# A change to a kernel

A Trainium2 kernel in raw Bass. Each change is traced through the code before it is run; then its result is given, and at the end why.

## The inputs

From the reference program:

~~~python
kernel_name = 'mk_gnn_preln_d1_gnn_r8_5683ff'
_drawn_inputs = setup_inputs
def setup_inputs(seed: int=0):
    np.random.seed(seed)
    _w = jnp.asarray
    def _rec_inputs():
        import jax
        import jax.numpy as jnp
        _gk = jax.random.key(seed)
        x = -8.776e-05 + 1 * jax.random.normal(jax.random.fold_in(_gk, 1), (1250, 512), jnp.float32)
        src = jax.random.randint(jax.random.fold_in(_gk, 2), (40000,), 0, 1250, jnp.int32)
        dst = jnp.minimum((1250 * jax.random.uniform(jax.random.fold_in(_gk, 3), (40000,)) ** 2.0).astype(jnp.int32), 9999)
        _o = jnp.argsort(dst, stable=True)
        src = src[_o]
        dst = dst[_o]
        return (x, src, dst)
    x, src, dst = _rec_inputs()
    def _L0_gnn_setup():
        import jax, jax.numpy as jnp
        import numpy as np
        N_NODES = 1250
        N_EDGES = 20000
        D_FEAT = 512
        OUT_CH = 512
        key = jax.random.key(seed)
        k1, k2, k3, k4 = jax.random.split(key, 4)
        x = jax.random.normal(k1, (N_NODES, D_FEAT), dtype=jnp.float32)
        edge_index = jax.random.randint(k2, (N_EDGES, 2), 0, N_NODES, dtype=jnp.int64)
        W = jax.random.normal(k3, (OUT_CH, 2 * D_FEAT), dtype=jnp.float32) / np.sqrt(2 * D_FEAT)
        b = jax.random.normal(k4, (OUT_CH,), dtype=jnp.float32) * 0.01
        return {'x': x, 'edge_index': edge_index, 'num_local_nodes': N_NODES, 'W': W, 'b': b}
    _L0_gnn_all = _L0_gnn_setup()
    _L0_gnn_in = {k: v for k, v in _L0_gnn_all.items() if k in ('W', 'b')}
    del _L0_gnn_all
    return {'x': x, 'src': src, 'dst': dst, 'L0_gnn_W': _L0_gnn_in['W'], 'L0_gnn_b': _L0_gnn_in['b']}
def setup_inputs(seed=0):
    import zlib
    import numpy as np
    out = dict(_drawn_inputs(seed))
    spreads = {}
    factors = {'L0_gnn_b': 4.142}
    for name, (base, spread) in spreads.items():
        noise = np.random.default_rng([zlib.crc32(name.encode()), seed]).standard_normal(out[name].shape)
        drawn = base * np.exp(spread * noise) if base else spread * noise
        out[name] = jnp.asarray(drawn.astype(out[name].dtype))
    for name, factor in factors.items():
        out[name] = (out[name] * factor).astype(out[name].dtype)
    return out
~~~

## The kernel

This version passes the check below.

~~~python
from contextlib import ExitStack
import concourse.bass as bass
from concourse import mybir
ALU = mybir.AluOpType
ACT = mybir.ActivationFunctionType
F32 = mybir.dt.float32
F16 = mybir.dt.float16
F32R = mybir.dt.float32r
I32 = mybir.dt.int32
P = 128
EPS = 1e-5
GROUP = 2
def bass_gnn_edge_messages(nc, x, src, dst, wt, bias, out):
    N, D = x.shape
    (E,) = src.shape
    KC = D // P
    NB = -(-N // P)
    LAST = N - (NB - 1) * P
    EP = max(p for p in range(1, P + 1) if E % p == 0)
    EC = E // EP
    GS = GROUP * P
    NG = (E + NB * (GS - 1)) // GS
    NT = NG * GROUP
    assert NT <= 512 and EC % NB == 0 and D == 512
    B = 8
    BATCHES = EC // B
    RB = 5
    EARLY = 2
    PAIRS = (NB - EARLY) // 2
    BPT = BATCHES // PAIRS
    FIRST = BPT // 4 * 2
    RG = 6
    RM = 4
    WG = 2
    T = 12
    TURNS = NG // T
    GATHER_AHEAD = 2
    EVEN_LAG = 2
    ODD_LAG = 1
    SPLIT_LAG = 2
    SUM_LAG = 3
    ADD_LAG = 4
    assert GROUP == 2 and T % RG == 0 and T % RM == 0 and RG % WG == 0 and NG % WG == 0 and 2 * RM <= 2 * KC
    assert (NB - EARLY) % 2 == 0 and BATCHES % PAIRS == 0 and BPT % RB == 0
    v_rows = nc.dram_tensor("v_rows", [N, D], F32, kind="Internal").ap()
    with ExitStack() as ctx:
        def sb(name, shape, dt):
            return ctx.enter_context(nc.sbuf_tensor(name, shape, dt))
        def sem(name):
            return ctx.enter_context(nc.semaphore(name))
        bank = [ctx.enter_context(nc.psum_tensor(f"bank{i}", [P, 512], F32)) for i in range(8)]
        acc = sb("acc", [P, NB, D], F32)
        w_sb = sb("w_sb", [P, 2 * KC, D], F32)
        b_sb = sb("b_sb", [P, D], F32)
        iota1 = sb("iota1", [P, P], F32)
        iota16 = sb("iota16", [P, NT], F16)
        pcol = sb("pcol", [P, 1], F32)
        ident = sb("ident", [P, P], F32)
        earlier = sb("earlier", [P, P], F32)
        ones = sb("ones", [P, EC], F32)
        zeros = sb("zeros", [EP, P], F16)
        iota_b = sb("iota_b", [P, P, B], F16)
        group_no = sb("group_no", [P, NG], F32)
        eps_col = sb("eps_col", [P, 1], F32)
        src_i = sb("src_i", [EP, EC], I32)
        dst_i = sb("dst_i", [EP, EC], I32)
        tmp_i = sb("tmp_i", [EP, EC], I32)
        blk_i = sb("blk_i", [EP, EC], I32)
        blk_f = sb("blk_f", [EP, EC], F32)
        node1 = sb("node1", [EP, EC], F32)
        dst_h = sb("dst_h", [EP, EC], F16)
        cnt = sb("cnt", [EP, NB], F32)
        pos = sb("pos", [EP, EC], F32)
        pos_i = sb("pos_i", [EP, EC], I32)
        pos_lo = sb("pos_lo", [EP, EC], F16)
        pos_hi = sb("pos_hi", [EP, EC], F32)
        tot_i = sb("tot_i", [P, NB], I32)
        ngr_i = sb("ngr_i", [P, NB], I32)
        ngr = sb("ngr", [P, NB], F32)
        g_end = sb("g_end", [P, NB], F32)
        g_start = sb("g_start", [P, NB], F32)
        off = sb("off", [P, NB], F32)
        gb_f = sb("gb_f", [P, NG], F32)
        gb_i = sb("gb_i", [1, NG], I32)
        end_i = sb("end_i", [1, NB], I32)
        stats = sb("stats", [P, NB, 6], F32)
        mv = sb("mv", [P, NB, 2], F32)
        std = sb("std", [P, NB], F32)
        rstd = sb("rstd", [P, NB], F32)
        nmr = sb("nmr", [P, NB], F32)
        h = sb("h", [P, 2, D], F32)
        hT = sb("hT", [P, 2, D], F32)
        v_out = sb("v_out", [P, 2, D], F32)
        u_f = sb("u_f", [P, 2, D], F32)
        u2 = sb("u2", [P, 2, NB, D], F32R)
        hot_lo = sb("hot_lo", [EP, RB, P, B], F16)
        hot_lo_d = sb("hot_lo_d", [EP, RB, P, B], F16)
        hot_lo_s = sb("hot_lo_s", [EP, RB, B, P], F16)
        slot_dst = sb("slot_dst", [P, NT], I32)
        slot_node1 = sb("slot_node1", [P, NT], F32)
        window = sb("window", [P, RG * GROUP], I32)
        ident_r = sb("ident_r", [P, P], F32R)
        hot = sb("hot", [P, RG, GROUP, P], F32R)
        hotT = sb("hotT", [P, 2, GROUP, P], F32R)
        ring = sb("ring", [P, max(RG * GROUP * D * 4, RB * B * NT * 2, 2 * NB * EC * 4) // 4], F32)
        v_t = ring[:, 0:RG * GROUP * D].rearrange("p (r t d) -> p r t d", t=GROUP, d=D)
        msg_high = sb("msg_high", [P, RM, D], F32R)
        msg_low = sb("msg_low", [P, RM, D], F32R)
        pre, msg = w_sb[:, 0:RM, :], w_sb[:, RM:2 * RM, :]
        flat = ring[0:EP, :]
        in_blk, running = (flat[:, n * NB * EC:(n + 1) * NB * EC].rearrange("p (b c) -> p b c", b=NB)
                           for n in range(2))
        hot_hi = flat.bitcast(F16)[:, 0:RB * B * NT].rearrange("p (m c t) -> p m c t", m=RB, c=B)
        place_d, place_s = bank[0], bank[1]
        ps_hT, ps_cnt = bank[2], bank[3]
        ps_u, ps_v = bank[4:6], bank[6:8]
        ps_spread = bank[0:4]
        ps_hotT = [bank[i] for i in (4, 5)]
        ps_agg = [bank[i] for i in (6, 7)]
        src_in, dst_in, b_in = sem("src_in"), sem("dst_in"), sem("b_in")
        w_in = [sem(f"w_in{i}") for i in range(2)]
        x_in = [sem(f"x_in{i}") for i in range(2)]
        rest_zero = sem("rest_zero")
        first_consts, consts = sem("first_consts"), sem("consts")
        masks = sem("masks")
        dve_step = sem("dve_step")
        counted, summed = sem("counted"), sem("summed")
        mv_ready, std_ready, norm_ready = sem("mv_ready"), sem("std_ready"), sem("norm_ready")
        h_ready, hT_done, hT_ready = sem("h_ready"), sem("hT_done"), sem("hT_ready")
        u_done, v_done = sem("u_done"), sem("v_done")
        u_biased, u_high, u_low = sem("u_biased"), sem("u_high"), sem("u_low")
        v_copied = sem("v_copied")
        v_stored = [sem(f"v_stored{i}") for i in range(2)]
        room = sem("room")
        lo_ready, operands_d, operands_s = sem("lo_ready"), sem("operands_d"), sem("operands_s")
        dst_table, nodes_ready, groups_ready = sem("dst_table"), sem("nodes_ready"), sem("groups_ready")
        window_ready = sem("window_ready")
        v_landed = [[sem(f"v_landed{r}_{t}") for t in range(GROUP)] for r in range(RG)]
        hot_ready, hotT_done, hotT_ready = sem("hot_ready"), sem("hotT_done"), sem("hotT_ready")
        spread = [sem(f"spread{t}") for t in range(GROUP)]
        u_placed, pre_ready = sem("u_placed"), sem("pre_ready")
        msg_ready = [sem(f"msg_ready{t}") for t in range(GROUP)]
        split_ready = sem("split_ready")
        gathers_let = sem("gathers_let")
        summed_groups, added = sem("summed_groups"), sem("added")
        out_stored = sem("out_stored")
        def nth(i, j):
            return i * T + j
        def nth_in_place(i, j):
            return i * (T // RG) + j // RG + 1
        def exists(i, j):
            return not isinstance(i, int) or 0 <= nth(i, j) < NG
        def at_least(i, j, n):
            return not isinstance(i, int) or nth(i, j) >= n
        def turns(eng, step, steps):
            for j in range(T):
                step(0, j)
            with eng.Fori(1, TURNS) as i:
                for j in range(T):
                    step(i, j)
            for k in range(TURNS * T, steps):
                step(k // T, k % T)
        def is_block(g):
            return not isinstance(g, int) or g < NB
        def prepare_turns(eng, block_work, batch, ahead=False, between=None):
            def turn(o):
                for par in range(2):
                    own = range(FIRST) if par == 0 else range(FIRST, BPT)
                    if ahead:
                        block_work(o * 2 + EARLY + par, par, o)
                    for m in own:
                        batch(o * BPT + m, m % RB)
                        if m == own[1] and not ahead:
                            block_work(o * 2 + EARLY + par, par, o)
            with eng.Fori(0, PAIRS - 1) as o:
                turn(o)
            if between is not None:
                between()
            turn(PAIRS - 1)
        block = ctx.enter_context(nc.Block())
        @block.sync
        def _(sp):
            sp.dma_start(acc[:, 0:EARLY, :], x[0:EARLY * P, :].rearrange("(b p) d -> p b d", p=P)).then_inc(x_in[0], 16)
            sp.dma_start(src_i[:], src.rearrange("(p c) -> p c", p=EP)).then_inc(src_in, 16)
            for part in range(2):
                sp.dma_start(w_sb[:, part * KC:(part + 1) * KC, :],
                             wt[part * D:(part + 1) * D, :].rearrange("(c p) o -> p c o", p=P)).then_inc(w_in[part], 16)
            sp.dma_start(acc[:, EARLY:NB - 1, :],
                         x[EARLY * P:(NB - 1) * P, :].rearrange("(b p) d -> p b d", p=P)).then_inc(x_in[1], 16)
            sp.wait_ge(rest_zero, 1)
            sp.dma_start(acc[0:LAST, NB - 1, :], x[(NB - 1) * P:N, :]).then_inc(x_in[1], 16)
            sp.dma_start(dst_i[:], dst.rearrange("(p c) -> p c", p=EP)).then_inc(dst_in, 16)
            sp.dma_start(b_sb[:], bias.rearrange("(a d) -> a d", a=1).to_broadcast([P, D])).then_inc(b_in, 16)
            for g in range(NB):
                rows = P if g < NB - 1 else LAST
                sp.wait_ge(v_copied, g + 1)
                sp.dma_start(v_rows[g * P:g * P + rows, :], v_out[0:rows, g % 2, :]).then_inc(v_stored[g % 2], 16)
            sp.wait_ge(groups_ready, 2)
            for g in range(NB - 1):
                end = sp.value_load(end_i[0:1, g:g + 1], min_val=1, max_val=NG)
                sp.wait_ge(added, end)
                sp.dma_start(out[g * P:(g + 1) * P, :], acc[:, g, :]).then_inc(out_stored, 16)
            sp.wait_ge(added, NG)
            sp.dma_start(out[(NB - 1) * P:N, :], acc[0:LAST, NB - 1, :]).then_inc(out_stored, 16)
            sp.wait_ge(out_stored, 16 * NB)
        @block.gpsimd
        def _(pool):
            nc.gpsimd.iota(iota1[:], pattern=[[1, P]], base=1, channel_multiplier=0,
                           allow_small_or_imprecise_dtypes=True).then_inc(first_consts, 1)
            nc.gpsimd.iota(pcol[:], pattern=[[1, 1]], base=1, channel_multiplier=1,
                           allow_small_or_imprecise_dtypes=True).then_inc(first_consts, 1)
            nc.gpsimd.memset(acc[:, NB - 1, :], 0.0).then_inc(rest_zero, 1)
            nc.gpsimd.memset(zeros[:], 0.0).then_inc(consts, 1)
            nc.gpsimd.iota(iota16[:], pattern=[[1, NT]], base=0, channel_multiplier=0,
                           allow_small_or_imprecise_dtypes=True).then_inc(consts, 1)
            nc.gpsimd.iota(iota_b[:], pattern=[[1, P], [0, B]], base=0, channel_multiplier=0,
                           allow_small_or_imprecise_dtypes=True).then_inc(consts, 1)
            nc.gpsimd.iota(group_no[:], pattern=[[1, NG]], base=0, channel_multiplier=0,
                           allow_small_or_imprecise_dtypes=True).then_inc(consts, 1)
            for g in range(NB):
                pool.wait_ge(u_high, g + 1)
                nc.gpsimd.tensor_tensor(u2[:, 1, g, :], u_f[:, g % 2, :], u2[:, 0, g, :],
                                        ALU.subtract).then_inc(u_low, 1)
            for par in range(2):
                pool.wait_ge(v_stored[par], 16 * ((NB + 1 - par) // 2))
            pool.wait_ge(window_ready, 1)
            def gather(j, t, **add):
                r = j % RG
                nc.gpsimd.indirect_dma_start(
                    out=v_t[:, r, t, :], out_offset=None, in_=v_rows,
                    in_offset=bass.IndirectOffsetOnAxis(ap=window[:, r * GROUP + t:r * GROUP + t + 1], axis=0),
                    **add).then_inc(v_landed[r][t], 16)
            for j in range(GATHER_AHEAD):
                gather(j, 1)
            def step(i, j):
                pool.wait_ge(u_placed, nth(i, j) + 1)
                pool.sem_inc(gathers_let, 1)
                gather(j, 0, compute_op=ALU.add)
                if exists(i, j + GATHER_AHEAD):
                    if at_least(i, j + GATHER_AHEAD, RG):
                        pool.wait_ge(pre_ready, nth(i, j + GATHER_AHEAD - RG) + 1)
                        pool.sem_inc(gathers_let, 1)
                    gather(j + GATHER_AHEAD, 1)
            turns(pool, step, NG)
        @block.vector
        def _(dve):
            chain = [0]
            def link(ins):
                chain[0] += 1
                ins.then_inc(dve_step, 1)
                dve.wait_ge(dve_step, chain[0])
            def statistics(first, last, part):
                dve.wait_ge(x_in[part], 16 if part == 0 else 32)
                for b in range(first, last):
                    rows = P if b < NB - 1 else LAST
                    ins = nc.vector.bn_stats(stats[0:rows, b, :], acc[0:rows, b, :])
                link(ins)
                for b in range(first, last):
                    rows = P if b < NB - 1 else LAST
                    ins = nc.vector.bn_aggr(mv[0:rows, b, :], stats[0:rows, b, :])
                ins.then_inc(mv_ready, 1)
            def norms(first, last, part):
                dve.wait_ge(std_ready, part + 1)
                link(nc.vector.reciprocal(rstd[:, first:last], std[:, first:last]))
                nc.vector.scalar_tensor_tensor(nmr[:, first:last], mv[:, first:last, 0], -1.0, rstd[:, first:last],
                                               ALU.mult, ALU.mult).then_inc(norm_ready, 1)
            def bias_u(g, par, o):
                dve.wait_ge(u_done, g + 1)
                if o is not None:
                    dve.wait_ge(u_low, g - 1)
                nc.vector.tensor_tensor(u_f[:, par, :], ps_u[par][:], b_sb[:], ALU.add).then_inc(u_biased, 1)
            nc.vector.memset(ones[:], 1.0)
            nc.vector.memset(eps_col[:], EPS)
            nc.vector.memset(mv[:, NB - 1, :], 0.0)
            dve.wait_ge(first_consts, 2)
            nc.vector.tensor_scalar(ident[:], iota1[:], pcol[:], None, ALU.is_equal)
            nc.vector.tensor_scalar(earlier[:], iota1[:], pcol[:], None, ALU.is_gt).then_inc(masks, 1)
            nc.vector.tensor_scalar(ident_r[:], iota1[:], pcol[:], None, ALU.is_equal)
            statistics(0, EARLY, 0)
            dve.wait_ge(src_in, 16)
            nc.vector.tensor_scalar(blk_i[:], src_i[:], 7, None, ALU.arith_shift_right)
            link(nc.vector.tensor_scalar(tmp_i[:], src_i[:], P - 1, None, ALU.bitwise_and))
            norms(0, EARLY, 0)
            nc.vector.tensor_scalar(node1[:], tmp_i[:], 1.0, None, ALU.add)
            link(nc.vector.tensor_copy(blk_f[:], blk_i[:]))
            for b in range(NB):
                last = nc.vector.tensor_scalar(in_blk[:, b, :], blk_f[:], float(b), None, ALU.is_equal)
            link(last)
            for b in range(NB):
                last = nc.vector.tensor_tensor_scan(running[:, b, :], ones[0:EP, 0:EC], in_blk[:, b, :],
                                                    0.0, ALU.mult, ALU.add)
            link(last)
            nc.vector.tensor_copy(cnt[:], running[:, :, EC - 1]).then_inc(counted, 1)
            dve.wait_ge(summed, 1)
            link(nc.vector.tensor_scalar(tot_i[:], ps_cnt[:, 16:16 + NB], float(GS - 1), None, ALU.add))
            link(nc.vector.tensor_scalar(ngr_i[:], tot_i[:], GS.bit_length() - 1, None, ALU.arith_shift_right))
            link(nc.vector.tensor_copy(ngr[:], ngr_i[:]))
            link(nc.vector.tensor_tensor_scan(g_end[:], ones[:, 0:NB], ngr[:], 0.0, ALU.mult, ALU.add))
            link(nc.vector.tensor_tensor(g_start[:], g_end[:], ngr[:], ALU.subtract))
            link(nc.vector.tensor_scalar(off[:], g_start[:], float(GS), -1.0, ALU.mult, ALU.add))
            link(nc.vector.tensor_tensor(off[0:EP, :], off[0:EP, :], ps_cnt[0:EP, 0:NB], ALU.add))
            statistics(EARLY, NB, 1)
            for b in range(NB):
                last = nc.vector.scalar_tensor_tensor(running[:, b, :], running[:, b, :], off[0:EP, b:b + 1],
                                                      in_blk[:, b, :], ALU.add, ALU.mult)
                if b == 0:
                    norms(EARLY, NB, 1)
                    dve.wait_ge(b_in, 16)
                    bias_u(0, 0, None)
            link(last)
            bias_u(1, 1, None)
            link(nc.vector.tensor_reduce(pos[:], running[:].rearrange("p b c -> p c b"),
                                         mybir.AxisListType.X, ALU.add))
            link(nc.vector.tensor_copy(pos_i[:], pos[:]))
            nc.vector.tensor_scalar(blk_i[:], pos_i[:], 7, None, ALU.arith_shift_right)
            link(nc.vector.tensor_scalar(tmp_i[:], pos_i[:], P - 1, None, ALU.bitwise_and))
            nc.vector.tensor_copy(pos_lo[:], tmp_i[:])
            nc.vector.tensor_copy(pos_hi[:], blk_i[:])
            dve.wait_ge(dst_in, 16)
            link(nc.vector.tensor_copy(dst_h[:], dst_i[:]))
            dve.wait_ge(consts, 4)
            def group_blocks():
                link(nc.vector.tensor_scalar(gb_f[:], group_no[:], g_end[:, 0:1], None, ALU.is_ge))
                for b in range(1, NB - 1):
                    link(nc.vector.scalar_tensor_tensor(gb_f[:], group_no[:], g_end[:, b:b + 1], gb_f[:],
                                                        ALU.is_ge, ALU.add))
                nc.vector.tensor_scalar(end_i[:], g_end[0:1, :], 1.0, None, ALU.max).then_inc(groups_ready, 1)
                nc.vector.tensor_copy(gb_i[:], gb_f[0:1, :]).then_inc(groups_ready, 1)
            def batch(m, par):
                dve.wait_ge(room, m + 1)
                cols = bass.ds(m * B, B)
                def over_slots(t):
                    return t[:, cols].rearrange("p (a c) -> p a c", a=1).to_broadcast([EP, P, B])
                nc.vector.tensor_tensor(hot_lo[:, par], iota_b[0:EP], over_slots(pos_lo),
                                        ALU.is_equal).then_inc(lo_ready, 1)
                for c in range(B):
                    nc.vector.tensor_scalar(hot_hi[:, par, c, :], iota16[0:EP, :], pos_hi[:, bass.ds(m * B + c, 1)],
                                            None, ALU.is_equal)
                dve.wait_ge(lo_ready, m + 1)
                nc.vector.tensor_tensor(hot_lo_d[:, par], hot_lo[:, par], over_slots(dst_h),
                                        ALU.mult).then_inc(operands_d, 1)
            prepare_turns(dve, bias_u, batch, between=group_blocks)
            dve.wait_ge(room, BATCHES + RB)
            nc.vector.tensor_copy(slot_node1[:], place_s[:, 0:NT]).then_inc(nodes_ready, 1)
            dve.wait_ge(nodes_ready, 1)
            def one_hots(i, j):
                if at_least(i, j, RG):
                    dve.wait_ge(summed_groups, nth(i, j - RG) + 1)
                of_slot = slot_node1[:, bass.ds(nth(i, j) * GROUP, GROUP)].rearrange("p (t a) -> p t a", a=1)
                nc.vector.tensor_tensor(hot[:, j % RG], iota1[:].rearrange("p (a n) -> p a n", a=1).to_broadcast([P, GROUP, P]),
                                        of_slot.to_broadcast([P, GROUP, P]), ALU.is_equal).then_inc(hot_ready, 1)
            one_hots(0, 0)
            one_hots(0, 1)
            def step(i, j):
                g = j - ADD_LAG
                if at_least(i, g, 0):
                    b = dve.value_load(gb_i[0:1, bass.ds(nth(i, g), 1)], min_val=0, max_val=NB - 1)
                    dve.wait_ge(summed_groups, nth(i, g) + 1)
                    if at_least(i, g, 1):
                        dve.wait_ge(added, nth(i, g))
                    a = acc[:, bass.ds(b, 1), :].rearrange("p a d -> p (a d)")
                    nc.vector.tensor_tensor(a, a, ps_agg[g % 2][:], ALU.add).then_inc(added, 1)
                if exists(i, j + 2):
                    one_hots(i, j + 2)
                if exists(i, j):
                    dve.wait_ge(v_landed[j % RG][1], 16 * nth_in_place(i, j))
                    dve.wait_ge(spread[1], nth(i, j) + 1)
                    nc.vector.tensor_tensor(pre[:, j % RM, :], v_t[:, j % RG, 1, :], ps_spread[j % 2 * GROUP + 1][:],
                                            ALU.add).then_inc(pre_ready, 1)
                g = j - SPLIT_LAG
                if exists(i, g):
                    dve.wait_ge(msg_ready[1], nth(i, g) + 1)
                    nc.vector.scalar_tensor_tensor(msg_low[:, g % RM, :], pre[:, g % RM, :], 0.0,
                                                   msg_high[:, g % RM, :], ALU.max,
                                                   ALU.subtract).then_inc(split_ready, 1)
            turns(dve, step, NG + ADD_LAG)
        @block.scalar
        def _(act):
            def normalize(g, par):
                nc.scalar.activation(h[:, par, :], acc[:, bass.ds(g, 1), :].rearrange("p a d -> p (a d)"),
                                     ACT.Relu, bias=nmr[:, bass.ds(g, 1)],
                                     scale=rstd[:, bass.ds(g, 1)]).then_inc(h_ready, 1)
            def turned_h(g, par):
                act.wait_ge(hT_done, g + 1)
                nc.scalar.copy(hT[:, par, :], ps_hT[:]).then_inc(hT_ready, 1)
            def parts(g, par, o):
                act.wait_ge(v_done, g + 1)
                if o is not None:
                    act.wait_ge(v_stored[par], 16 * (o + 1))
                nc.scalar.copy(v_out[:, par, :], ps_v[par][:]).then_inc(v_copied, 1)
                act.wait_ge(u_biased, g + 1)
                nc.scalar.copy(u2[:, 0, bass.ds(g, 1), :].rearrange("p a d -> p (a d)"),
                               u_f[:, par, :]).then_inc(u_high, 1)
            act.wait_ge(mv_ready, 1)
            nc.scalar.activation(std[:, 0:EARLY], mv[:, 0:EARLY, 1], ACT.Sqrt, bias=eps_col[:]).then_inc(std_ready, 1)
            act.wait_ge(norm_ready, 1)
            for g in range(EARLY):
                normalize(g, g)
            turned_h(0, 0)
            turned_h(1, 1)
            act.wait_ge(mv_ready, 2)
            nc.scalar.activation(std[:, EARLY:NB], mv[:, EARLY:NB, 1], ACT.Sqrt,
                                 bias=eps_col[:]).then_inc(std_ready, 1)
            act.wait_ge(norm_ready, 2)
            normalize(2, 0)
            normalize(3, 1)
            act.wait_ge(v_done, 1)
            turned_h(2, 0)
            parts(0, 0, None)
            parts(1, 1, None)
            def block_work(g, par, o):
                parts(g, par, o)
                if is_block(g + 1):
                    turned_h(g + 1, 1 - par)
                if is_block(g + 2):
                    normalize(g + 2, par)
            def batch(m, par):
                act.wait_ge(lo_ready, m + 1)
                for c in range(B):
                    ins = nc.scalar.activation(hot_lo_s[:, par, c, :], hot_lo[:, par, :, c], ACT.Copy,
                                               scale=node1[:, bass.ds(m * B + c, 1)])
                ins.then_inc(operands_s, 1)
            prepare_turns(act, block_work, batch)
            act.wait_ge(room, BATCHES + RB)
            nc.scalar.copy(window[:], place_d[:, 0:RG * GROUP]).then_inc(window_ready, 1)
            nc.scalar.copy(slot_dst[:], place_d[:, 0:NT]).then_inc(dst_table, 1)
            def turned(i, j):
                act.wait_ge(hotT_done, nth(i, j) + 1)
                nc.scalar.copy(hotT[:, j % 2].rearrange("p t n -> p (t n)"),
                               ps_hotT[j % 2][:, 0:GROUP * P]).then_inc(hotT_ready, 1)
            turned(0, 0)
            act.wait_ge(dst_table, 1)
            def step(i, j):
                if exists(i, j + 1):
                    turned(i, j + 1)
                if exists(i, j):
                    act.wait_ge(spread[0], nth(i, j) + 1)
                    nc.scalar.copy(v_t[:, j % RG, 0, :], ps_spread[j % 2 * GROUP][:]).then_inc(u_placed, 1)
                g = j - ODD_LAG
                if exists(i, g):
                    if not exists(i, j + 1):
                        act.wait_ge(summed_groups, nth(i, g - RM) + 1)
                    act.wait_ge(pre_ready, nth(i, g) + 1)
                    nc.scalar.activation(msg_high[:, g % RM, :], pre[:, g % RM, :], ACT.Relu).then_inc(msg_ready[1], 1)
                g = j - EVEN_LAG
                if exists(i, g):
                    act.wait_ge(v_landed[g % RG][0], 16 * nth_in_place(i, g))
                    nc.scalar.activation(msg[:, g % RM, :], v_t[:, g % RG, 0, :], ACT.Relu).then_inc(msg_ready[0], 1)
                    if g % WG == WG - 1 and exists(i, g + RG):
                        w = (g - WG + 1) % RG * GROUP
                        nc.scalar.copy(window[:, w:w + WG * GROUP],
                                       slot_dst[:, bass.ds(nth(i, g - WG + 1 + RG) * GROUP, WG * GROUP)])
            turns(act, step, NG + EVEN_LAG)
        @block.tensor
        def _(pe):
            def turn_h(g, par):
                pe.wait_ge(h_ready, g + 1)
                for c in range(KC):
                    last = nc.tensor.transpose(ps_hT[:, c * P:(c + 1) * P], h[:, par, c * P:(c + 1) * P], ident[:])
                last.then_inc(hT_done, 1)
            def product(g, par, o, between=None):
                pe.wait_ge(hT_ready, g + 1)
                if o is not None:
                    pe.wait_ge(u_biased, g - 1)
                else:
                    pe.wait_ge(w_in[0], 16)
                for c in range(KC):
                    last = nc.tensor.matmul(ps_u[par][:], hT[:, par, c * P:(c + 1) * P], w_sb[:, c, :],
                                            start=(c == 0), stop=(c == KC - 1))
                last.then_inc(u_done, 1)
                if between is not None:
                    between()
                if o is not None:
                    pe.wait_ge(v_copied, g - 1)
                else:
                    pe.wait_ge(w_in[1], 16)
                for c in range(KC):
                    last = nc.tensor.matmul(ps_v[par][:], hT[:, par, c * P:(c + 1) * P], w_sb[:, KC + c, :],
                                            start=(c == 0), stop=(c == KC - 1))
                last.then_inc(v_done, 1)
            pe.sem_inc(room, RB)
            pe.wait_ge(masks, 1)
            turn_h(0, 0)
            pe.wait_ge(hT_ready, 1)
            turn_h(1, 1)
            def sum_counts():
                pe.wait_ge(counted, 1)
                nc.tensor.matmul(ps_cnt[0:EP, 0:NB], earlier[0:EP, 0:EP], cnt[:], start=True, stop=True)
                nc.tensor.matmul(ps_cnt[:, 16:16 + NB], ones[0:EP, 0:P], cnt[:], start=True, stop=True).then_inc(summed, 1)
            product(0, 0, None, between=sum_counts)
            product(1, 1, None)
            turn_h(2, 0)
            pe.wait_ge(consts, 2)
            for table in (place_d, place_s):
                nc.tensor.matmul(table[:, 0:NT], zeros[:], iota16[0:EP, :], start=True, stop=False,
                                 skip_group_check=True)
            def block_work(g, par, o):
                product(g, par, o)
                if is_block(g + 1):
                    turn_h(g + 1, 1 - par)
            def batch(m, par):
                pe.wait_ge(operands_d, m + 1)
                pe.wait_ge(operands_s, m + 1)
                for c in range(B):
                    end = isinstance(m, int) and m == BATCHES - 1 and c == B - 1
                    nc.tensor.matmul(place_d[:, 0:NT], hot_lo_d[:, par, :, c], hot_hi[:, par, c, :],
                                     start=False, stop=end, skip_group_check=True)
                    last = nc.tensor.matmul(place_s[:, 0:NT], hot_lo_s[:, par, c, :], hot_hi[:, par, c, :],
                                            start=False, stop=end, skip_group_check=True)
                last.then_inc(room, 1)
            prepare_turns(pe, block_work, batch, ahead=True)
            pe.wait_ge(nodes_ready, 1)
            pe.wait_ge(groups_ready, 2)
            pe.wait_ge(u_low, NB)
            def turn_hots(i, j):
                pe.wait_ge(hot_ready, nth(i, j) + 1)
                for t in range(GROUP):
                    last = nc.tensor.matmul(ps_hotT[j % 2][:, t * P:(t + 1) * P], hot[:, j % RG, t, :], ident_r[:],
                                            start=True, stop=True)
                last.then_inc(hotT_done, 1)
            turn_hots(0, 0)
            def step(i, j):
                if exists(i, j + 1):
                    turn_hots(i, j + 1)
                if exists(i, j):
                    b = pe.value_load(gb_i[0:1, bass.ds(nth(i, j), 1)], min_val=0, max_val=NB - 1)
                    pe.wait_ge(hotT_ready, nth(i, j) + 1)
                    if not exists(i, j + 1):
                        pe.wait_ge(pre_ready, nth(i, j) - 1)
                    for t in range(GROUP):
                        for part in range(2):
                            last = nc.tensor.matmul(
                                ps_spread[j % 2 * GROUP + t][:], hotT[:, j % 2, t, :],
                                u2[:, part, bass.ds(b, 1), :].rearrange("p a d -> p (a d)"),
                                start=(part == 0), stop=(part == 1))
                        last.then_inc(spread[t], 1)
                g = j - SUM_LAG
                if at_least(i, g, 0):
                    if not exists(i, j + 1):
                        pe.wait_ge(added, nth(i, g) - 1)
                    pe.wait_ge(split_ready, nth(i, g) + 1)
                    nc.tensor.matmul(ps_agg[g % 2][:], hot[:, g % RG, 1, :], msg_high[:, g % RM, :],
                                     start=True, stop=False)
                    nc.tensor.matmul(ps_agg[g % 2][:], hot[:, g % RG, 1, :], msg_low[:, g % RM, :],
                                     start=False, stop=False)
                    pe.wait_ge(msg_ready[0], nth(i, g) + 1)
                    nc.tensor.matmul(ps_agg[g % 2][:], hot[:, g % RG, 0, :].bitcast(F32), msg[:, g % RM, :],
                                     start=False, stop=True).then_inc(summed_groups, 1)
            turns(pe, step, NG + SUM_LAG)
def kernel(**inputs):
    import numpy as np
    import concourse.bacc as bacc
    from concourse.bass_utils import run_bass_kernel_spmd
    nc = bacc.Bacc("TRN2", target_bir_lowering=False, num_devices=1)
    laid = {
        "x": np.ascontiguousarray(inputs["x"]),
        "src": np.ascontiguousarray(inputs["src"]),
        "dst": np.ascontiguousarray(inputs["dst"]),
        "wt": np.ascontiguousarray(np.asarray(inputs["L0_gnn_W"]).T),
        "bias": np.ascontiguousarray(inputs["L0_gnn_b"]),
    }
    args = {k: nc.dram_tensor(f"in_{k}", a.shape, mybir.dt.from_np(a.dtype), kind="ExternalInput").ap()
            for k, a in laid.items()}
    out = nc.dram_tensor("out_0", laid["x"].shape, F32, kind="ExternalOutput").ap()
    bass_gnn_edge_messages(nc, args["x"], args["src"], args["dst"], args["wt"], args["bias"], out)
    r = run_bass_kernel_spmd(nc, [{f"in_{k}": a for k, a in laid.items()}], core_ids=[0])
    return r.results[0]["out_0"]
~~~

## The check

Each version is built for the chip and then run in the instruction-level simulator with its race detector on. The run must end, and the outputs must be finite and agree with the reference within bounds. A version can fail by a data race, a semaphore race, a deadlock, NaN or inf, wrong values, a read of memory that it has not written, or a refusal by the build. The simulator fills memory that was never written with NaN and refuses most reads of bytes that still belong to an earlier tile. The race detector takes semaphore waits and drains, with what follows from them, as order. Queue order serves between TensorE's matmuls and transposes, except in the row-tile case below; on another engine it does not order a compute instruction's write after an earlier compute instruction's read, whatever the distance. It also counts as data races, when nothing orders them, two engines on one PSUM bank and 32-partition quadrant, reads included; two matmuls from different row tiles of one tiling mode into one bank and quadrant; and two Pool instructions in which different Q7 cores both read or both write the same 16 partitions, the cores being counted from each operand's start partition. A wait on an engine's compute instruction covers its earlier compute instructions. Most reads of SBUF or PSUM bytes last written under another tensor's name are refused, padding included.

## Change 1, to the kernel above

~~~diff
--- before.py
+++ after.py
@@ -5,6 +5,7 @@
 ACT = mybir.ActivationFunctionType
 F32 = mybir.dt.float32
 F16 = mybir.dt.float16
+BF16 = mybir.dt.bfloat16
 F32R = mybir.dt.float32r
 I32 = mybir.dt.int32
 P = 128
@@ -21,7 +22,10 @@
     GS = GROUP * P
     NG = (E + NB * (GS - 1)) // GS
     NT = NG * GROUP
-    assert NT <= 512 and EC % NB == 0 and D == 512
+    assert NT <= 512 and EC % NB == 0 and D == 512 and N <= 2048
+    FRACTION, BIAS = 23, 127
+    NODE_EXP = BIAS - P // 2
+    LOW = 10
     B = 8
     BATCHES = EC // B
     RB = 5
@@ -65,10 +69,12 @@
         src_i = sb("src_i", [EP, EC], I32)
         dst_i = sb("dst_i", [EP, EC], I32)
         tmp_i = sb("tmp_i", [EP, EC], I32)
+        dst_1024 = sb("dst_1024", [EP, EC], I32)
         blk_i = sb("blk_i", [EP, EC], I32)
         blk_f = sb("blk_f", [EP, EC], F32)
-        node1 = sb("node1", [EP, EC], F32)
-        dst_h = sb("dst_h", [EP, EC], F16)
+        node_exp = sb("node_exp", [EP, EC], I32)
+        sign = sb("sign", [EP, EC], F32)
+        dst_frac = sb("dst_frac", [EP, EC], F32)
         cnt = sb("cnt", [EP, NB], F32)
         pos = sb("pos", [EP, EC], F32)
         pos_i = sb("pos_i", [EP, EC], I32)
@@ -94,9 +100,9 @@
         u_f = sb("u_f", [P, 2, D], F32)
         u2 = sb("u2", [P, 2, NB, D], F32R)
         hot_lo = sb("hot_lo", [EP, RB, P, B], F16)
-        hot_lo_d = sb("hot_lo_d", [EP, RB, P, B], F16)
-        hot_lo_s = sb("hot_lo_s", [EP, RB, B, P], F16)
+        hot_lo_d = sb("hot_lo_d", [EP, RB, B, P], F16)
         slot_dst = sb("slot_dst", [P, NT], I32)
+        node_bits, low_bits, high_bits = (sb(n, [P, NT], I32) for n in ("node_bits", "low_bits", "high_bits"))
         slot_node1 = sb("slot_node1", [P, NT], F32)
         window = sb("window", [P, RG * GROUP], I32)
         ident_r = sb("ident_r", [P, P], F32R)
@@ -110,8 +116,8 @@
         flat = ring[0:EP, :]
         in_blk, running = (flat[:, n * NB * EC:(n + 1) * NB * EC].rearrange("p (b c) -> p b c", b=NB)
                            for n in range(2))
-        hot_hi = flat.bitcast(F16)[:, 0:RB * B * NT].rearrange("p (m c t) -> p m c t", m=RB, c=B)
-        place_d, place_s = bank[0], bank[1]
+        hot_hi = flat.bitcast(BF16)[:, 0:RB * B * NT].rearrange("p (m c t) -> p m c t", m=RB, c=B)
+        place = bank[0]
         ps_hT, ps_cnt = bank[2], bank[3]
         ps_u, ps_v = bank[4:6], bank[6:8]
         ps_spread = bank[0:4]
@@ -132,8 +138,9 @@
         v_copied = sem("v_copied")
         v_stored = [sem(f"v_stored{i}") for i in range(2)]
         room = sem("room")
-        lo_ready, operands_d, operands_s = sem("lo_ready"), sem("operands_d"), sem("operands_s")
-        dst_table, nodes_ready, groups_ready = sem("dst_table"), sem("nodes_ready"), sem("groups_ready")
+        dst_ready = sem("dst_ready")
+        lo_ready, operands_hi, operands_lo = sem("lo_ready"), sem("operands_hi"), sem("operands_lo")
+        heads_ready, tables_ready, groups_ready = sem("heads_ready"), sem("tables_ready"), sem("groups_ready")
         window_ready = sem("window_ready")
         v_landed = [[sem(f"v_landed{r}_{t}") for t in range(GROUP)] for r in range(RG)]
         hot_ready, hotT_done, hotT_ready = sem("hot_ready"), sem("hotT_done"), sem("hotT_ready")
@@ -182,6 +189,7 @@
         def _(sp):
             sp.dma_start(acc[:, 0:EARLY, :], x[0:EARLY * P, :].rearrange("(b p) d -> p b d", p=P)).then_inc(x_in[0], 16)
             sp.dma_start(src_i[:], src.rearrange("(p c) -> p c", p=EP)).then_inc(src_in, 16)
+            sp.dma_start(dst_i[:], dst.rearrange("(p c) -> p c", p=EP)).then_inc(dst_in, 16)
             for part in range(2):
                 sp.dma_start(w_sb[:, part * KC:(part + 1) * KC, :],
                              wt[part * D:(part + 1) * D, :].rearrange("(c p) o -> p c o", p=P)).then_inc(w_in[part], 16)
@@ -189,7 +197,6 @@
                          x[EARLY * P:(NB - 1) * P, :].rearrange("(b p) d -> p b d", p=P)).then_inc(x_in[1], 16)
             sp.wait_ge(rest_zero, 1)
             sp.dma_start(acc[0:LAST, NB - 1, :], x[(NB - 1) * P:N, :]).then_inc(x_in[1], 16)
-            sp.dma_start(dst_i[:], dst.rearrange("(p c) -> p c", p=EP)).then_inc(dst_in, 16)
             sp.dma_start(b_sb[:], bias.rearrange("(a d) -> a d", a=1).to_broadcast([P, D])).then_inc(b_in, 16)
             for g in range(NB):
                 rows = P if g < NB - 1 else LAST
@@ -279,9 +286,9 @@
             statistics(0, EARLY, 0)
             dve.wait_ge(src_in, 16)
             nc.vector.tensor_scalar(blk_i[:], src_i[:], 7, None, ALU.arith_shift_right)
-            link(nc.vector.tensor_scalar(tmp_i[:], src_i[:], P - 1, None, ALU.bitwise_and))
+            link(nc.vector.tensor_scalar(tmp_i[:], src_i[:], P - 1, FRACTION, ALU.bitwise_and, ALU.logical_shift_left))
             norms(0, EARLY, 0)
-            nc.vector.tensor_scalar(node1[:], tmp_i[:], 1.0, None, ALU.add)
+            nc.vector.tensor_scalar(node_exp[:], tmp_i[:], float((NODE_EXP + 1) << FRACTION), None, ALU.add)
             link(nc.vector.tensor_copy(blk_f[:], blk_i[:]))
             for b in range(NB):
                 last = nc.vector.tensor_scalar(in_blk[:, b, :], blk_f[:], float(b), None, ALU.is_equal)
@@ -291,6 +298,12 @@
                                                     0.0, ALU.mult, ALU.add)
             link(last)
             nc.vector.tensor_copy(cnt[:], running[:, :, EC - 1]).then_inc(counted, 1)
+            dve.wait_ge(dst_in, 16)
+            nc.vector.tensor_scalar(dst_1024[:], dst_i[:], LOW, None, ALU.arith_shift_right)
+            link(nc.vector.tensor_scalar(tmp_i[:], dst_i[:], (1 << LOW) - 1, None, ALU.bitwise_and))
+            nc.vector.tensor_scalar(sign[:], dst_1024[:], -2.0, 1.0, ALU.mult, ALU.add)
+            link(nc.vector.tensor_scalar(dst_frac[:], tmp_i[:], 2.0 ** -LOW, 1.0, ALU.mult, ALU.add))
+            nc.vector.tensor_tensor(dst_frac[:], dst_frac[:], sign[:], ALU.mult).then_inc(dst_ready, 1)
             dve.wait_ge(summed, 1)
             link(nc.vector.tensor_scalar(tot_i[:], ps_cnt[:, 16:16 + NB], float(GS - 1), None, ALU.add))
             link(nc.vector.tensor_scalar(ngr_i[:], tot_i[:], GS.bit_length() - 1, None, ALU.arith_shift_right))
@@ -315,9 +328,7 @@
             nc.vector.tensor_scalar(blk_i[:], pos_i[:], 7, None, ALU.arith_shift_right)
             link(nc.vector.tensor_scalar(tmp_i[:], pos_i[:], P - 1, None, ALU.bitwise_and))
             nc.vector.tensor_copy(pos_lo[:], tmp_i[:])
-            nc.vector.tensor_copy(pos_hi[:], blk_i[:])
-            dve.wait_ge(dst_in, 16)
-            link(nc.vector.tensor_copy(dst_h[:], dst_i[:]))
+            link(nc.vector.tensor_copy(pos_hi[:], blk_i[:]))
             dve.wait_ge(consts, 4)
             def group_blocks():
                 link(nc.vector.tensor_scalar(gb_f[:], group_no[:], g_end[:, 0:1], None, ALU.is_ge))
@@ -334,15 +345,25 @@
                 nc.vector.tensor_tensor(hot_lo[:, par], iota_b[0:EP], over_slots(pos_lo),
                                         ALU.is_equal).then_inc(lo_ready, 1)
                 for c in range(B):
-                    nc.vector.tensor_scalar(hot_hi[:, par, c, :], iota16[0:EP, :], pos_hi[:, bass.ds(m * B + c, 1)],
-                                            None, ALU.is_equal)
-                dve.wait_ge(lo_ready, m + 1)
-                nc.vector.tensor_tensor(hot_lo_d[:, par], hot_lo[:, par], over_slots(dst_h),
-                                        ALU.mult).then_inc(operands_d, 1)
+                    col = bass.ds(m * B + c, 1)
+                    last = nc.vector.tensor_scalar(hot_hi[:, par, c, :], iota16[0:EP, :], pos_hi[:, col],
+                                                   node_exp[:, col].bitcast(F32), ALU.is_equal, ALU.mult)
+                last.then_inc(operands_hi, 1)
             prepare_turns(dve, bias_u, batch, between=group_blocks)
+            def decode(first, last):
+                bits = place[:, first:last].bitcast(I32)
+                for field, shift, mask in ((node_bits, FRACTION, 2 * BIAS + 1), (low_bits, FRACTION - LOW, (1 << LOW) - 1),
+                                           (high_bits, 31 - LOW, 1 << LOW)):
+                    ins = nc.vector.tensor_scalar(field[:, first:last], bits, shift, mask,
+                                                  ALU.arith_shift_right, ALU.bitwise_and)
+                link(ins)
+                nc.vector.tensor_tensor(slot_dst[:, first:last], low_bits[:, first:last], high_bits[:, first:last],
+                                        ALU.add).then_inc(heads_ready, 1)
+                nc.vector.tensor_scalar(slot_node1[:, first:last], node_bits[:, first:last], -float(NODE_EXP), 0.0,
+                                        ALU.add, ALU.max).then_inc(tables_ready, 1)
             dve.wait_ge(room, BATCHES + RB)
-            nc.vector.tensor_copy(slot_node1[:], place_s[:, 0:NT]).then_inc(nodes_ready, 1)
-            dve.wait_ge(nodes_ready, 1)
+            decode(0, RG * GROUP)
+            dve.wait_ge(tables_ready, 1)
             def one_hots(i, j):
                 if at_least(i, j, RG):
                     dve.wait_ge(summed_groups, nth(i, j - RG) + 1)
@@ -351,6 +372,8 @@
                                         of_slot.to_broadcast([P, GROUP, P]), ALU.is_equal).then_inc(hot_ready, 1)
             one_hots(0, 0)
             one_hots(0, 1)
+            decode(RG * GROUP, NT)
+            dve.wait_ge(tables_ready, 2)
             def step(i, j):
                 g = j - ADD_LAG
                 if at_least(i, g, 0):
@@ -417,19 +440,19 @@
             def batch(m, par):
                 act.wait_ge(lo_ready, m + 1)
                 for c in range(B):
-                    ins = nc.scalar.activation(hot_lo_s[:, par, c, :], hot_lo[:, par, :, c], ACT.Copy,
-                                               scale=node1[:, bass.ds(m * B + c, 1)])
-                ins.then_inc(operands_s, 1)
+                    ins = nc.scalar.activation(hot_lo_d[:, par, c, :], hot_lo[:, par, :, c], ACT.Copy,
+                                               scale=dst_frac[:, bass.ds(m * B + c, 1)])
+                ins.then_inc(operands_lo, 1)
+            act.wait_ge(dst_ready, 1)
             prepare_turns(act, block_work, batch)
-            act.wait_ge(room, BATCHES + RB)
-            nc.scalar.copy(window[:], place_d[:, 0:RG * GROUP]).then_inc(window_ready, 1)
-            nc.scalar.copy(slot_dst[:], place_d[:, 0:NT]).then_inc(dst_table, 1)
+            act.wait_ge(heads_ready, 1)
+            nc.scalar.copy(window[:], slot_dst[:, 0:RG * GROUP]).then_inc(window_ready, 1)
             def turned(i, j):
                 act.wait_ge(hotT_done, nth(i, j) + 1)
                 nc.scalar.copy(hotT[:, j % 2].rearrange("p t n -> p (t n)"),
                                ps_hotT[j % 2][:, 0:GROUP * P]).then_inc(hotT_ready, 1)
             turned(0, 0)
-            act.wait_ge(dst_table, 1)
+            act.wait_ge(heads_ready, 2)
             def step(i, j):
                 if exists(i, j + 1):
                     turned(i, j + 1)
@@ -491,25 +514,21 @@
             product(1, 1, None)
             turn_h(2, 0)
             pe.wait_ge(consts, 2)
-            for table in (place_d, place_s):
-                nc.tensor.matmul(table[:, 0:NT], zeros[:], iota16[0:EP, :], start=True, stop=False,
-                                 skip_group_check=True)
+            nc.tensor.matmul(place[:, 0:NT], zeros[:], iota16[0:EP, :], start=True, stop=False,
+                             skip_group_check=True)
             def block_work(g, par, o):
                 product(g, par, o)
                 if is_block(g + 1):
                     turn_h(g + 1, 1 - par)
             def batch(m, par):
-                pe.wait_ge(operands_d, m + 1)
-                pe.wait_ge(operands_s, m + 1)
+                pe.wait_ge(operands_lo, m + 1)
+                pe.wait_ge(operands_hi, m + 1)
                 for c in range(B):
                     end = isinstance(m, int) and m == BATCHES - 1 and c == B - 1
-                    nc.tensor.matmul(place_d[:, 0:NT], hot_lo_d[:, par, :, c], hot_hi[:, par, c, :],
-                                     start=False, stop=end, skip_group_check=True)
-                    last = nc.tensor.matmul(place_s[:, 0:NT], hot_lo_s[:, par, c, :], hot_hi[:, par, c, :],
+                    last = nc.tensor.matmul(place[:, 0:NT], hot_lo_d[:, par, c, :], hot_hi[:, par, c, :],
                                             start=False, stop=end, skip_group_check=True)
                 last.then_inc(room, 1)
             prepare_turns(pe, block_work, batch, ahead=True)
-            pe.wait_ge(nodes_ready, 1)
             pe.wait_ge(groups_ready, 2)
             pe.wait_ge(u_low, NB)
             def turn_hots(i, j):
~~~

### Trace

1. The diff in order.
- Constants: BF16, FRACTION=23, BIAS=127, NODE_EXP=127-64=63, LOW=10; N<=2048 asserted.
- Buffers: dst_1024, node_exp, sign, dst_frac added; node1, dst_h and hot_lo_s removed; hot_lo_d becomes [EP,RB,B,P]; node_bits, low_bits, high_bits added ([P,NT] I32).
- hot_hi is viewed as BF16; one table `place` = bank 0.
- Semaphores: dst_ready, operands_hi, operands_lo, heads_ready, tables_ready replace operands_d, operands_s, dst_table, nodes_ready.
- sync: the dst DMA moves earlier.
- vector: source and destination encoding, batch, decode. scalar: hot_lo_d scaled by dst_frac; window from slot_dst. tensor: one matmul per edge column; wait on nodes_ready removed.

2. Sizes. E=40000, N=1250, D=512, NB=10, LAST=98. EP=125, EC=320. GS=256, NG=(40000+2550)//256=166, NT=332. BATCHES=40, PAIRS=4, BPT=10, FIRST=4, TURNS=13. Space: removed are node1 1280, dst_h 640 and hot_lo_s 10240 bytes; added are dst_1024, node_exp, sign and dst_frac at 1280 each = 5120, and three tables of 1328 = 3984. That is a net shrink of 3056 bytes.

3. Encoding. Does each slot's product survive? hot_hi = is_equal * node_exp viewed as fp32. node_exp bits = (tmp<<23) + (64<<23), tmp in 0..127, so the exponent field is 64..191, a value 2^(-63)..2^64, exactly bf16. The add runs in fp32: tmp<<23 is at most 127*2^23, seven significant bits; the sum is at most 191*2^23 = 1602224128 < 2^31. Multiples of 2^23 with eight bits are exact, and the int32 write is exact. Mask followed by shift are both bitwise ops on int32 with integer immediates, one instruction, so raw mode is consistent.

4. dst_frac: dst in 0..1249. dst_1024 is 0 or 1; sign = 1-2*that. dst_frac = ±(1+low/1024). fp16 carries ten fraction bits, so hot_lo_d in F16 is exact. The scalar engine computes Copy(scale*hot), hot in {0,1}; the sign of a zero is harmless. No bias is supplied, and the passing code used the same call with node1, whose scale was likewise a [P,1] F32.

5. The matmul mixes F16 stationary (hot_lo_d) with BF16 moving (hot_hi). Does the builder allow it? Both are 2-byte floating types; the earlier code mixed none here. The Trainium skill states no rule against mixing them; elsewhere `hot.bitcast(F32)` was used beside F32 msg to avoid an fp32/F32R mix, which shows that a mix with fp32 needs care. A 16-bit pair widens to fp32 in the array. The product is one nonzero term per slot, 11 significant bits times a power of two, exact in fp32. Range 2^-63..2^65 is finite. The opening matmul is zeros F16 against iota16 F16, unchanged.

6. Accumulation. Each slot receives at most one edge; other terms are ±0. An empty slot is 0 or perhaps -0. The start matmul writes +0, and +0 plus -0 is +0. For a slot with a negative product, subsequent additions of zero leave it. Could an empty slot become -0? Only if every addend is -0; the start gave +0·values = +0. So empty bits are 0. Were it -0, high_bits would be 1024, still inside the 1250 rows.

7. decode. bits>>23 & 255 is the exponent: value = 2^(tmp+64-127) times [1,2), exponent 64+tmp. Minus 63 gives tmp+1 in 1..128, matching slot_node1 = node+1; empty: max(0-63,0)=0. low: arithmetic shift by 13, & 1023 gives the top ten fraction bits. high: shift by 31-10=21, & 1024: arithmetic shift puts the sign bit 31 at bit 10. Mask 1024 picks it. The sum is low+1024*sign = dst. Empty gives 0, a legal row. The edge's group gives the src block, so source is right.

8. PSUM read as int32: element aligned. One PSUM input. `place` bitcast on an AP slice keeps 4 bytes. Is the scalar2 mask 255 = 2*127+1: yes. Order: room >= 40+5=45 is waited before decode; room rises by 5 and then 40. PE's batch loop ends at 45, so the last matmul has completed. Second decode follows on the same engine after that wait.

9. Bank 0 conflict: PE's step writes ps_spread[0]=bank[0] on group 0. Before, nodes_ready gated it (and the scalar reads were gated through hotT). Now the decode(24..332) reads bank 0 after one_hots(0,0) and (0,1). What orders PE's spread(0,0) after the second decode's three reads? PE step(0,0): turn_hots(0,1) needs hot_ready>=2, which precedes the second decode on vector; then hotT_ready>=1. Scalar's `turned(0,0)` comes before `act.wait_ge(heads_ready, 2)`, so hotT_ready 1 can precede the second decode. The spread(0,0) matmul would write bank 0, all 128 partitions.

10. Test other waits on the PE path before it: groups_ready>=2 is set in group_blocks, before the last prepare turn. `pe.wait_ge(u_low, NB)` is older pool work on blocks, finished independently. turn_hots(0,0) waits hot_ready>=1, (0,1) waits hot_ready>=2. value_load of gb_i waits nothing. `pe.wait_ge(hotT_ready, nth(i, j) + 1)` = 1 with nth(0,0)=0. Scalar's sequence: heads_ready>=1 (first decode), window copy, turned(0,0) → hotT_ready 1. None depends on the second decode. `if not exists(i, j + 1)` is false here.

11. Is hot_ready later than the decode by issue? Vector issues one_hots(0,0), one_hots(0,1), then decode(24,332). hot_ready=2 is raised when one_hots(0,1) completes, before the three reads of bank 0. Vector's reads: three instructions of 308 elements from PSUM. PE after hot_ready 1: two transposing matmuls, then scalar's copy, then spread. By time, one_hots(0,1) plus the three reads take about 1.5 µs, while hotT comes from hot_ready 1 through a PE pass and a ScalarE copy of 256 columns, roughly equal. Regardless of timing, no semaphore orders the read of bank 0 on vector with the write on PE.

12. Does turn_hots(0,1) with hotT_ready(2) matter? Not for spread(0,0), which needs only 1. Group 0 part t=0 writes bank 0 with start=True, overwriting all 512 columns including 24..331; the decode would then read spread values, giving wrong indices. The race detector counts it as unordered accesses and also as a bank conflict in one quadrant.

13. Remaining places. slot_dst first half is read by scalar after heads_ready>=1, whose completion covers it. dst_frac: dst_ready awaited before batches; vector's tmp_i rewrite later (positions) follows earlier reads of tmp_i on the same engine, with link between (the link after dst_frac waits on completion of both). The link on low tmp_i after node_exp read: link(blk_f copy) covers it. hot_hi reuse: room waits. hot_lo reuse: hot_lo is read by scalar, operands_lo→PE→room. in_blk/running aliased with hot_hi: the links after pos reduce cover them. tables_ready 1 and 2 are both vector, in order.

14. Weighing. Encoding, decoding and space close. The F16 by BF16 matmul is a smaller doubt for the build. The unordered pair, vector's second decode of bank 0 against PE's first spread into bank 0, has no wait on any path and holds on every schedule as a detector finding. Forecast: a data race.

Verdict before the run: it fails with a data race (chance of passing: 7 in 100).

### Result

The version failed with a data race.

~~~text
PsumBankConflict: PSUM bank conflict (core 0): PE WRITE(bank0) and the earlier DVE READ(bank0) both use PSUM bank 0, partitions 0-31, and nothing orders them: the earlier instruction is DVE instruction #474 and engine PE is only synchronized with DVE instructions through #471.
Prior Instruction I-1667 : DVE TensorScalarPtr out=[dt.int32@high_bits_set+12:[[332, 128], [1, 320]]] in=[dt.int32@bank0_set+12:[[512, 128], [1, 320]], 21, 1024] op0=AluOpType.arith_shift_right reverse0=False op1=AluOpType.bitwise_and reverse1=False apply_transpose=False is_tensor_scalar_addr=False is_scalar_tensor_tensor=False is_tensor_tensor_scan=False negate_second_output=False  update:S[dve_step]++1
Current Instruction I-4228 :  PE Matmult out=[dt.float32@bank0_set:[[512, 128], [1, 512]]] in=[dt.float32r@u2_set:R[PE_tmp_4226][[10240, 128], [1, 512]], dt.float32r@hotT_set:[[512, 128], [1, 128]]] start_tensor_calc=True stop_tensor_calc=False tile_size=(128, 128) tile_position=(0, 0) 
~~~

## Trying a fix

Step 9 found it: DVE #474, the `high_bits` shift of `decode(RG * GROUP, NT)`, reads bank 0 while PE's first spread writes it, with PE synchronized only through #471. The message's offset is 12, not 24. PE needs `heads_ready` at 2, raised after that read's `link`.

~~~diff
--- before.py
+++ after.py
@@ -539,4 +539,5 @@
                 last.then_inc(hotT_done, 1)
             turn_hots(0, 0)
+            pe.wait_ge(heads_ready, 2)
             def step(i, j):
                 if exists(i, j + 1):
~~~

The second `heads_ready` increment follows the `link` after all three bank reads, so every spread comes after them. Vector reaches it without needing PE beyond `room` at 45, and PE's last batch precedes the new wait, so no cycle appears. Only two increments exist, both on vector, so the count is exact. No space is added. The remaining risk is a value fault in the encoding, or the F16 by BF16 matmul, hidden by the race; the recounted arithmetic makes it small. Chance of passing: 88 in 100.

The patched version passed the check.

The run confirms that `pe.wait_ge(heads_ready, 2)` closes the race and that no further fault stops the version in the simulator; the patched version was not run on a chip. The wait cures the fault. It gives up a little overlap: `turn_hots(0, 1)`, which does not touch bank 0, now also waits, as it would not if the wait stood just before the spread matmuls. The split decode and the encoding stay whole.

## Why change 1 failed

A matmul that writes a PSUM bank must be ordered, directly or through other engines, after every earlier read of that bank by another engine in a 32-partition quadrant that it writes, whichever columns each touches.

In the passing kernel both `place_d` copies stand ahead of `turned(0, 0)` on ScalarE, so `hotT_ready` covers bank 0; `nodes_ready` covers the VectorE read of bank 1. The change moved the reads to VectorE and split them.

A run on a chip can go wrong: the Trainium skill's PSUM page says a TensorE write meeting a VectorE read in one bank and quadrant raises `PSUM_COLLISION` and mostly returns wrong read data. Whether they overlap there was not run.

The trace in hindsight. The forecast was right. Steps 9 and 10 decided it by following every wait before the first spread.
- Step 9, "decode(24..332)": `RG * GROUP` is 6*2 = 12, so the call is `decode(12, 332)`.
- Step 9, "Before, nodes_ready gated it": PE did wait for it, but it covered VectorE's read of bank 1 and no read of bank 0. The bracket in the same step names what ordered the bank 0 reads.
- Step 11, "308 elements": 320 per read. Its path to the spread also leaves out `turn_hots(0, 1)`, which step 9 names and which stands before the spread in PE's queue.
- Step 12, "24..331": 12..331.
- Step 13, "slot_dst first half": the first decode writes 12 of the 332 columns.

Step 11's "about 1.5 µs" is a guess and nothing rests on it. The patched version keeps the F16 by BF16 matmul and the bit encoding, so the doubts in step 5 and in the encoding steps are settled for build and simulator.

To carry over. When reads of a PSUM bank move to another engine or are split, recheck each later matmul into that bank and a quadrant that was read: some wait on its path must be met only after the last of those reads, not just the first part.
